# A change to a kernel

A Trainium2 kernel in Tile for eight cores. Each change is traced through the code before it is run; then its result is given, and at the end why.

## The inputs

From the reference program:

~~~python
kernel_name = 'mk_flamingo_gated_d1_seqx_r8_6c934b'
~~~

The reference program's inputs, by name, type and shape, before any split over the cores:

~~~text
x: bfloat16 [16, 128, 256]
ctx_2048: bfloat16 [16, 128, 256]
mask_Bx1x2048_fk1: bfloat16 [16, 1, 256]
g_xattn: bfloat16 [1]
g_ffn: bfloat16 [1]
L0_xattn_Wq: bfloat16 [128, 128]
L0_xattn_bq: bfloat16 [128]
L0_xattn_Wk: bfloat16 [128, 128]
L0_xattn_bk: bfloat16 [128]
L0_xattn_Wv: bfloat16 [128, 128]
L0_xattn_bv: bfloat16 [128]
L0_ffn_W_gate: bfloat16 [16, 256]
L0_ffn_W_qkv: bfloat16 [768, 256]
~~~

## The kernel

This version passes the check below. Lines that stand in the diff are not repeated here, as marked.

~~~python
import math
from concourse import mybir
from concourse.masks import make_identity
F32 = mybir.dt.float32
BF16 = mybir.dt.bfloat16
U32 = mybir.dt.uint32
# ... lines 7 to 12 stand in the diff
        "x": (CORES, None, None),
        "ctx_2048": (CORES, None, None),
        "mask_Bx1x2048_fk1": (CORES, None, None),
    }
def kernel(tc, ins, outs):
    nc = tc.nc
    out = outs[0]
    x, ctx, msk = ins["x"], ins["ctx_2048"], ins["mask_Bx1x2048_fk1"]
    with (
        tc.sbuf_pool(name="const", bufs=1) as cp,
        tc.sbuf_pool(name="work", bufs=2) as wp,
        tc.sbuf_pool(name="probs", bufs=4) as pp,
        tc.psum_pool(name="ps_s", bufs=2) as ps_s,
# ... lines 26 to 64 stand in the diff
            nc.gpsimd.memset(sel[:], 1.0)
            for base, cm in ((0, 1), (width - 1, -1)):
                nc.gpsimd.affine_select(
                    out=sel[:], in_=sel[:], compare_op=ALU.is_ge, fill=0.0, base=base,
                    pattern=[[-width * cm, n], [-width * n * cm, groups]], channel_multiplier=cm,
                )
            m = cp.tile([128, n], F32, name=name)
            nc.vector.tensor_reduce(out=m[:], in_=sel[:], axis=AX.X, op=ALU.add)
            return m
        jmask = band("jmask", 8, 4)
        vmask = band("vmask", 16, 2)
# ... lines 76 to 82 stand in the diff
        nc.gpsimd.iota(iota16[:], pattern=[[1, 16]], base=0, channel_multiplier=0,
                       allow_small_or_imprecise_dtypes=True)
# ... lines 85 to 211 stand in the diff
                for gi in range(2):
                    g = 2 * u.pr + gi
                    nc.tensor.matmul(
                        u.sc[:, gi, 256 * s : 256 * s + 256],
                        lhsT=km[32 * g : 32 * g + 32, u.j, u.b, 128 * s : 128 * s + 128],
                        rhs=q_sb[32 * g : 32 * g + 32, u.b, :], start=True, stop=True,
                    )
        def expo(u):
            u.p = pp.tile([128, 2, 2, 256], BF16, tag="p", name="p")
            nc.scalar.activation(out=u.p[:].rearrange("p g s t -> p (g s t)"),
                                 in_=u.sc[:].rearrange("p g f -> p (g f)"),
                                 func=ACTF.Exp, scale=1.0 / math.sqrt(8.0))
        def values(u):
            if u.j == 0:
                po[u.b, u.pr] = ps_o.tile([128, 2, 8, 9], F32, tag="o", name="po")
            o = po[u.b, u.pr]
            for gi in range(2):
                hl = 4 * gi + u.j
                for tt in range(2):
                    for s in range(2):
                        nc.tensor.matmul(
                            o[:, tt, hl, :], lhsT=u.p[:, gi, s, 128 * tt : 128 * tt + 128],
                            rhs=vT[:, u.b, s, 8 * u.pr + hl, :], start=(s == 0), stop=(s == 1),
# ... lines 235 to 383 stand in the diff
        for i in range(n):
            if i + 1 < n:
                scores(units[i + 1])
            expo(units[i])
            if i > 0:
# ... lines 389 to 405 stand in the diff
~~~

## The check

Each version is built for the chip and then run in the instruction-level simulator with its race detector on. The run must end, and the outputs must be finite and agree with the reference within bounds. A version can fail by a data race, a semaphore race, a deadlock, NaN or inf, wrong values, a read of memory that it has not written, or a refusal by the build. The simulator fills memory that was never written with NaN and refuses most reads of bytes that still belong to an earlier tile. Tile gives a tile its slot at its first write; tiles of one tag take their slots in the order in which the code first writes them, while other ready work may be reordered; a deadlock over slots is found when the kernel is built. The race detector takes semaphore waits and drains, with what follows from them, as order. Queue order serves between TensorE's matmuls and transposes, except in the row-tile case below; on another engine it does not order a compute instruction's write after an earlier compute instruction's read, whatever the distance. It also counts as data races, when nothing orders them, two engines on one PSUM bank and 32-partition quadrant, reads included; two matmuls from different row tiles of one tiling mode into one bank and quadrant; and two Pool instructions in which different Q7 cores both read or both write the same 16 partitions, the cores being counted from each operand's start partition. A wait on an engine's compute instruction covers its earlier compute instructions. Most reads of SBUF or PSUM bytes last written under another tensor's name are refused, padding included.

## Change 1, to the kernel above

~~~diff
--- before.py
+++ after.py
@@ -7,6 +7,7 @@
 ALU = mybir.AluOpType
 ACTF = mybir.ActivationFunctionType
 AX = mybir.AxisListType
+ENG = mybir.EngineType
 CORES = ("core_a", "core_b", "hbm")
 def input_shard_spec():
     return {
@@ -26,39 +27,44 @@
         tc.psum_pool(name="ps_o", bufs=2) as ps_o,
         tc.psum_pool(name="ps_m", bufs=2) as ps_m,
     ):
+        sched = tc.manual_schedule(engines={ENG.PE, ENG.Activation, ENG.DVE, ENG.Pool, ENG.SP})
+        sched.__enter__()
         x_sb = cp.tile([128, 2, 256], BF16, name="x_sb")
         c_sb = cp.tile([128, 2, 256], BF16, name="c_sb")
         w3 = cp.tile([128, 3, 128], BF16, name="w3")
         wqkv = cp.tile([128, 6, 256], BF16, name="wqkv")
         wg = cp.tile([16, 256], BF16, name="wg")
-        rows = cp.tile([1, 3, 128], BF16, name="rows")
-        mrow = cp.tile([1, 4, 128], BF16, name="mrow")
-        grow = cp.tile([1, 2], BF16, name="grow")
+        bvrow = cp.tile([1, 128], BF16, name="bvrow")
+        cbf = cp.tile([128, 8], BF16, name="cbf")
         ident = cp.tile([128, 128], BF16, name="ident")
+        def col(ap):
+            return ap.rearrange("(p a) -> p a", a=1)
+        with nc.allow_non_contiguous_dma(reason="columns"):
+            nc.sync.dma_start(out=x_sb[:, 0, :], in_=x[0])
+            nc.scalar.dma_start(out=w3[:, 1, :], in_=ins["L0_xattn_Wk"][:, :])
+            nc.scalar.dma_start(out=c_sb[:, 0, :], in_=ctx[0])
+            nc.sync.dma_start(out=w3[:, 0, :], in_=ins["L0_xattn_Wq"][:, :])
+            nc.sync.dma_start(out=cbf[:, 0:1], in_=col(ins["L0_xattn_bk"][:]))
+            nc.sync.dma_start(out=cbf[:, 1:2], in_=col(ins["L0_xattn_bq"][:]))
+            nc.scalar.preload_act_table_set("natural_log_exp_and_others")
+            nc.sync.dma_start(out=w3[:, 2, :], in_=ins["L0_xattn_Wv"][:, :])
+            nc.sync.dma_start(out=cbf[:, 2:6], in_=msk[:, :, :].rearrange("b a (s p) -> p (b a s)", p=128))
+            nc.sync.dma_start(out=bvrow[0:1], in_=ins["L0_xattn_bv"][:].rearrange("(a f) -> a f", a=1))
+            nc.sync.dma_start(out=c_sb[:, 1, :], in_=ctx[1])
+            nc.sync.dma_start(out=x_sb[:, 1, :], in_=x[1])
+            nc.sync.dma_start(out=cbf[:, 6:7], in_=col(ins["g_xattn"][:]).to_broadcast([128, 1]))
+            nc.sync.dma_start(out=cbf[:, 7:8], in_=col(ins["g_ffn"][:]).to_broadcast([128, 1]))
+            nc.sync.dma_start(out=wqkv[:], in_=ins["L0_ffn_W_qkv"][:, :].rearrange("(i p) c -> p i c", p=128))
+            nc.sync.dma_start(out=wg[:], in_=ins["L0_ffn_W_gate"][:, :])
         make_identity(nc, ident[:])
-        nc.sync.dma_start(out=x_sb[:, 0, :], in_=x[0])
-        nc.scalar.dma_start(out=w3[:, 1, :], in_=ins["L0_xattn_Wk"][:, :])
-        nc.scalar.dma_start(out=c_sb[:], in_=ctx[:, :, :].rearrange("b c t -> c b t"))
-        nc.scalar.preload_act_table_set("natural_log_exp_and_others")
-        nc.sync.dma_start(out=w3[:, 0, :], in_=ins["L0_xattn_Wq"][:, :])
-        nc.sync.dma_start(out=w3[:, 2, :], in_=ins["L0_xattn_Wv"][:, :])
-        nc.sync.dma_start(out=x_sb[:, 1, :], in_=x[1])
-        def row(ap):
-            return ap.rearrange("(a f) -> a f", a=1)
-        nc.gpsimd.dma_start(out=rows[0:1, 1, :], in_=row(ins["L0_xattn_bk"][:]))
-        nc.gpsimd.dma_start(out=rows[0:1, 0, :], in_=row(ins["L0_xattn_bq"][:]))
-        nc.sync.dma_start(out=mrow[0:1], in_=msk[:, :, :].rearrange("b a (s p) -> a (b s) p", p=128))
-        nc.sync.dma_start(out=rows[0:1, 2, :], in_=row(ins["L0_xattn_bv"][:]))
-        nc.sync.dma_start(out=wqkv[:], in_=ins["L0_ffn_W_qkv"][:, :].rearrange("(i p) c -> p i c", p=128))
-        nc.sync.dma_start(out=wg[:], in_=ins["L0_ffn_W_gate"][:, :])
-        nc.gpsimd.dma_start(out=grow[0:1, 0:1], in_=row(ins["g_xattn"][:]))
-        nc.gpsimd.dma_start(out=grow[0:1, 1:2], in_=row(ins["g_ffn"][:]))
         ones = cp.tile([1, 128], BF16, name="ones")
         nc.vector.memset(ones[:], 1.0)
         eps = cp.tile([128, 1], F32, name="eps")
         nc.vector.memset(eps[:], 1e-5)
         half = cp.tile([128, 1], F32, name="half")
         nc.vector.memset(half[:], -0.5)
+        mcol = cp.tile([128, 1], BF16, name="mcol")
+        nc.vector.memset(mcol[:], 1.0 / 256)
         def band(name, width, n):
             groups = 128 // (width * n)
             sel = cp.tile([128, n, groups], F32, name=name + "_s")
@@ -76,7 +82,7 @@
         neg = cp.tile([128, 128], BF16, name="neg")
         nc.gpsimd.memset(neg[:], 0.0)
         nc.gpsimd.affine_select(
-            out=neg[:], in_=neg[:], compare_op=ALU.is_ge, fill=-1.0e6, base=0,
+            out=neg[:], in_=neg[:], compare_op=ALU.is_ge, fill=-1.0e30, base=0,
             pattern=[[1, 128]], channel_multiplier=-1,
         )
         iota16 = cp.tile([128, 16], F32, name="iota16")
@@ -85,127 +91,133 @@
         vsh = [cp.tile([128, 17], BF16, name=f"vsh{b}") for b in range(2)]
         for b in range(2):
             nc.gpsimd.memset(vsh[b][:], 1.0)
-        def stats(src, key, on_act):
-            st = cp.tile([128, 6], F32, name="st" + key)
-            mv = cp.tile([128, 2], F32, name="mv" + key)
-            rs = cp.tile([128, 1], F32, name="rs" + key)
-            nc.vector.bn_stats(out=st[:], in_=src)
-            nc.vector.bn_aggr(out=mv[:], in_=st[:])
-            if on_act:
-                ln = cp.tile([128, 1], F32, name="ln" + key)
-                nc.scalar.activation(out=ln[:], in_=mv[:, 1:2], func=ACTF.Ln, bias=eps[:])
-                nc.scalar.activation(out=rs[:], in_=ln[:], func=ACTF.Exp, scale=-0.5)
-            else:
-                ve = cp.tile([128, 1], F32, name="ve" + key)
-                nc.vector.tensor_scalar(out=ve[:], in0=mv[:, 1:2], scalar1=1e-5, scalar2=None, op0=ALU.add)
-                nc.gpsimd.tensor_tensor(out=rs[:], in0=ve[:], in1=half[:], op=ALU.pow)
-            return mv, rs
         xn = cp.tile([128, 2, 256], BF16, name="xn")
-        xc = cp.tile([128, 2, 256], F32, name="xc")
         q_sb = cp.tile([128, 2, 256], BF16, name="q_sb")
-        k_sb = cp.tile([128, 2, 256], BF16, name="k_sb")
         km = cp.tile([128, 4, 2, 256], BF16, name="km")
         vT = cp.tile([128, 2, 2, 16, 9], BF16, name="vT")
         w3T = cp.tile([128, 3, 128], BF16, name="w3T")
         cols = cp.tile([128, 8], F32, name="cols")
+        kbias = cp.tile([128, 4], F32, name="kbias")
         gt = cp.tile([128, 2], F32, name="gt")
-        dmask = cp.tile([128, 4, 128], BF16, name="dmask")
-        mean1 = [None, None]
-        mv, rs = stats(x_sb[:, 0, :], "a0", True)
-        mean1[0] = mv
-        nc.vector.tensor_scalar(out=xn[:, 0, :], in0=x_sb[:, 0, :], scalar1=mv[:, 0:1], scalar2=rs[:],
-                                op0=ALU.subtract, op1=ALU.mult)
-        pc = ps_m.tile([128, 8], F32, tag="m", name="pc")
-        for i in (1, 0):
-            nc.tensor.matmul(pc[:, i : i + 1], lhsT=rows[0:1, i, :], rhs=ones[0:1, 0:1], start=True, stop=True)
-        nc.vector.tensor_copy(cols[:, 0:2], pc[:, 0:2])
-        for i in (1, 0, 2):
-            pw = ps_o.tile([128, 128], BF16, tag="o", name="pw")
-            nc.tensor.transpose(pw[:], w3[:, i, :], ident[:])
-            if i == 1:
-                nc.scalar.copy(w3T[:, i, :], pw[:])
-            else:
-                nc.vector.tensor_copy(w3T[:, i, :], pw[:])
-        for b in range(2):
-            pk = ps_m.tile([128, 256], F32, tag="m", name="pk")
-            nc.tensor.matmul(pk[:], lhsT=w3T[:, 1, :], rhs=c_sb[:, b, :], start=True, stop=True)
-            if b == 0:
-                nc.scalar.activation(out=k_sb[:, b, :], in_=pk[:], func=ACTF.Identity, bias=cols[:, 1:2])
-            else:
-                nc.vector.tensor_scalar(out=k_sb[:, b, :], in0=pk[:], scalar1=cols[:, 1:2], scalar2=None, op0=ALU.add)
-                mv, rs = stats(x_sb[:, 1, :], "a1", False)
-                mean1[1] = mv
-                nc.vector.tensor_scalar(out=xn[:, 1, :], in0=x_sb[:, 1, :], scalar1=mv[:, 0:1], scalar2=rs[:],
-                                        op0=ALU.subtract, op1=ALU.mult)
-            pq = ps_m.tile([128, 256], F32, tag="m", name="pq")
-            nc.tensor.matmul(pq[:], lhsT=w3T[:, 0, :], rhs=xn[:, b, :], start=True, stop=True)
-            nc.vector.tensor_scalar(out=q_sb[:, b, :], in0=pq[:], scalar1=cols[:, 0:1], scalar2=None, op0=ALU.add)
-            for j in range(4):
-                nc.vector.tensor_scalar(out=km[:, j, b, :], in0=k_sb[:, b, :], scalar1=jmask[:, j : j + 1],
-                                        scalar2=None, op0=ALU.mult)
-            if b == 0:
-                pc2 = ps_m.tile([128, 8], F32, tag="m", name="pc2")
-                for i in range(4):
-                    nc.tensor.matmul(pc2[:, 2 + i : 3 + i], lhsT=mrow[0:1, i, :], rhs=ones[0:1, 0:1], start=True, stop=True)
-                nc.tensor.matmul(pc2[:, 6:8], lhsT=ones[0:1, 0:128], rhs=grow[0:1, :], start=True, stop=True)
-                nc.vector.tensor_copy(cols[:, 2:8], pc2[:, 2:8])
+        tmg = cp.tile([128, 4], F32, name="tmg")
+        xt_in = cp.tile([128, 2, 2, 128], BF16, name="xt_in")
+        def bn(b):
+            st = cp.tile([128, 6], F32, name=f"st{b}")
+            mv = cp.tile([128, 2], F32, name=f"mv{b}")
+            nc.vector.bn_stats(out=st[:], in_=x_sb[:, b, :])
+            nc.vector.bn_aggr(out=mv[:], in_=st[:])
+            return mv
+        def normed(b, mv, rs):
+            nc.vector.tensor_scalar(out=xn[:, b, :], in0=x_sb[:, b, :], scalar1=mv[:, 0:1], scalar2=rs[:],
+                                    op0=ALU.subtract, op1=ALU.mult)
+        mv0 = bn(0)
+        ln0 = cp.tile([128, 1], F32, name="ln0")
+        rs0 = cp.tile([128, 1], F32, name="rs0")
+        nc.scalar.activation(out=ln0[:], in_=mv0[:, 1:2], func=ACTF.Ln, bias=eps[:])
+        nc.scalar.activation(out=rs0[:], in_=ln0[:], func=ACTF.Exp, scale=-0.5)
+        pw = ps_m.tile([128, 3, 128], BF16, tag="m", name="pw")
+        nc.tensor.transpose(pw[:, 1, :], w3[:, 1, :], ident[:])
+        nc.vector.tensor_copy(w3T[:, 1, :], pw[:, 1, :])
+        nc.tensor.transpose(pw[:, 0, :], w3[:, 0, :], ident[:])
+        nc.vector.tensor_copy(w3T[:, 0, :], pw[:, 0, :])
+        pk0 = ps_o.tile([128, 256], F32, tag="o", name="pk0")
+        nc.tensor.matmul(pk0[:], lhsT=w3T[:, 1, :], rhs=c_sb[:, 0, :], start=True, stop=True)
+        normed(0, mv0, rs0)
+        nc.vector.tensor_copy(cols[:, 0:2], cbf[:, 0:2])
+        nc.vector.tensor_scalar(out=kbias[:], in0=jmask[:], scalar1=cols[:, 0:1], scalar2=None, op0=ALU.mult)
+        pq0 = ps_o.tile([128, 256], F32, tag="o", name="pq0")
+        nc.tensor.matmul(pq0[:], lhsT=w3T[:, 0, :], rhs=xn[:, 0, :], start=True, stop=True)
+        nc.vector.tensor_scalar(out=km[:, 0, 0, :], in0=pk0[:], scalar1=cols[:, 0:1], scalar2=jmask[:, 0:1],
+                                op0=ALU.add, op1=ALU.mult)
+        nc.vector.tensor_scalar(out=q_sb[:, 0, :], in0=pq0[:], scalar1=cols[:, 1:2], scalar2=None, op0=ALU.add)
+        for j in range(1, 4):
+            nc.scalar.activation(out=km[:, j, 0, :], in_=pk0[:], func=ACTF.Identity, bias=kbias[:, j : j + 1],
+                                 scale=jmask[:, j : j + 1])
+        def v_weights():
+            nc.tensor.transpose(pw[:, 2, :], w3[:, 2, :], ident[:])
+            nc.vector.tensor_copy(w3T[:, 2, :], pw[:, 2, :])
+            nc.vector.tensor_copy(cols[:, 2:8], cbf[:, 2:8])
+        def v_project(b):
             pv = ps_m.tile([128, 2, 128], F32, tag="m", name="pv")
             for s in range(2):
                 nc.tensor.matmul(pv[:, s, :], lhsT=c_sb[:, b, 128 * s : 128 * s + 128], rhs=w3T[:, 2, :],
                                  start=True, stop=False)
-                nc.tensor.matmul(pv[:, s, :], lhsT=ones[0:1, 0:128], rhs=rows[0:1, 2, :], start=False, stop=True)
+                nc.tensor.matmul(pv[:, s, :], lhsT=ones[0:1, 0:128], rhs=bvrow[0:1, :], start=False, stop=True)
             for s in range(2):
                 mc = cols[:, 2 + 2 * b + s : 3 + 2 * b + s]
                 nc.vector.tensor_scalar(out=vT[:, b, s, :, 0:8], in0=pv[:, s, :].rearrange("p (h d) -> p h d", d=8),
                                         scalar1=mc, scalar2=None, op0=ALU.mult)
                 nc.gpsimd.tensor_copy(vT[:, b, s, :, 8], mc.to_broadcast([128, 16]))
-        nc.scalar.activation(out=gt[:], in_=cols[:, 6:8], func=ACTF.Exp, scale=2.0)
-        nc.vector.tensor_scalar(out=gt[:], in0=gt[:], scalar1=1.0, scalar2=None, op0=ALU.add)
-        nc.vector.reciprocal(gt[:], gt[:])
-        nc.vector.tensor_scalar(out=gt[:], in0=gt[:], scalar1=-2.0, scalar2=1.0, op0=ALU.mult, op1=ALU.add)
-        for i in range(4):
-            nc.gpsimd.tensor_scalar(out=dmask[:, i, :], in0=ident[:], scalar1=cols[:, 2 + i : 3 + i],
-                                    scalar2=1.0, op0=ALU.mult, op1=ALU.mult)
-        for b in range(2):
-            nc.vector.tensor_scalar(out=xc[:, b, :], in0=x_sb[:, b, :], scalar1=mean1[b][:, 0:1], scalar2=None,
-                                    op0=ALU.subtract)
-        wT = cp.tile([128, 2, 784], BF16, name="wT")
-        def ffn_weights():
-            ws = cp.tile([128, 6], F32, name="ws")
-            nc.vector.tensor_reduce(out=ws[:], in_=wqkv[:], axis=AX.X, op=ALU.add)
-            wgs = cp.tile([16, 1], F32, name="wgs")
-            nc.vector.tensor_reduce(out=wgs[:], in_=wg[:], axis=AX.X, op=ALU.add)
-            nc.vector.tensor_scalar(out=ws[:], in0=ws[:], scalar1=-1.0 / 256, scalar2=None, op0=ALU.mult)
-            nc.vector.tensor_scalar(out=wgs[:], in0=wgs[:], scalar1=-1.0 / 256, scalar2=None, op0=ALU.mult)
-            wc = cp.tile([128, 6, 256], BF16, name="wc")
-            wgc = cp.tile([16, 256], BF16, name="wgc")
+        def gates():
+            nc.scalar.activation(out=gt[:], in_=cols[:, 6:8], func=ACTF.Exp, scale=2.0)
+            nc.vector.tensor_scalar(out=gt[:], in0=gt[:], scalar1=1.0, scalar2=None, op0=ALU.add)
+            nc.vector.reciprocal(gt[:], gt[:])
+            nc.vector.tensor_scalar(out=gt[:], in0=gt[:], scalar1=-2.0, scalar2=1.0, op0=ALU.mult, op1=ALU.add)
+            nc.vector.tensor_scalar(out=tmg[:], in0=cols[:, 2:6], scalar1=gt[:, 0:1], scalar2=None, op0=ALU.mult)
+        rs1 = cp.tile([128, 1], F32, name="rs1")
+        def norm1():
+            mv1 = bn(1)
+            ve = cp.tile([128, 1], F32, name="ve")
+            nc.vector.tensor_scalar(out=ve[:], in0=mv1[:, 1:2], scalar1=1e-5, scalar2=None, op0=ALU.add)
+            nc.gpsimd.tensor_tensor(out=rs1[:], in0=ve[:], in1=half[:], op=ALU.pow)
+            return mv1
+        def qk1(mv1):
+            normed(1, mv1, rs1)
+            pk = ps_m.tile([128, 256], F32, tag="m", name="pk1")
+            nc.tensor.matmul(pk[:], lhsT=w3T[:, 1, :], rhs=c_sb[:, 1, :], start=True, stop=True)
+            pq = ps_m.tile([128, 256], F32, tag="m", name="pq1")
+            nc.tensor.matmul(pq[:], lhsT=w3T[:, 0, :], rhs=xn[:, 1, :], start=True, stop=True)
+            for j in range(4):
+                nc.vector.tensor_scalar(out=km[:, j, 1, :], in0=pk[:], scalar1=cols[:, 0:1], scalar2=jmask[:, j : j + 1],
+                                        op0=ALU.add, op1=ALU.mult)
+            nc.vector.tensor_scalar(out=q_sb[:, 1, :], in0=pq[:], scalar1=cols[:, 1:2], scalar2=None, op0=ALU.add)
+        def x_transposes():
+            pt = ps_m.tile([128, 2, 2, 128], BF16, tag="m", name="ptx")
+            for b in range(2):
+                for ct in range(2):
+                    nc.tensor.transpose(pt[:, b, ct, :], x_sb[:, b, 128 * ct : 128 * ct + 128], ident[:])
+            nc.vector.tensor_copy(xt_in[:], pt[:])
+        wT = cp.tile([128, 2, 785], BF16, name="wT")
+        ws = cp.tile([128, 6], F32, name="ws")
+        wgs = cp.tile([16, 1], F32, name="wgs")
+        wc = cp.tile([128, 6, 256], BF16, name="wc")
+        wgc = cp.tile([16, 256], BF16, name="wgc")
+        def fw_sums(a):
+            nc.vector.tensor_reduce(out=ws[:, 2 * a : 2 * a + 2], in_=wqkv[:, 2 * a : 2 * a + 2, :], axis=AX.X, op=ALU.add)
+            nc.vector.tensor_scalar(out=ws[:, 2 * a : 2 * a + 2], in0=ws[:, 2 * a : 2 * a + 2], scalar1=-1.0 / 256,
+                                    scalar2=None, op0=ALU.mult)
+            if a == 0:
+                nc.vector.tensor_reduce(out=wgs[:], in_=wg[:], axis=AX.X, op=ALU.add)
+                nc.vector.tensor_scalar(out=wgs[:], in0=wgs[:], scalar1=-1.0 / 256, scalar2=None, op0=ALU.mult)
+                nc.gpsimd.tensor_scalar(out=wgc[:], in0=wg[:], scalar1=wgs[:], scalar2=None, op0=ALU.add)
+                nc.vector.memset(wT[:, :, 784:785], 1.0 / 256)
+            for i in (2 * a, 2 * a + 1):
+                nc.gpsimd.tensor_scalar(out=wc[:, i, :], in0=wqkv[:, i, :], scalar1=ws[:, i : i + 1], scalar2=None,
+                                        op0=ALU.add)
+        def fw_transposes(ct):
+            pt = ps_m.tile([128, 1024], BF16, tag="m", name="pt")
             for i in range(6):
-                nc.vector.tensor_scalar(out=wc[:, i, :], in0=wqkv[:, i, :], scalar1=ws[:, i : i + 1], scalar2=None,
-                                        op0=ALU.add)
-            nc.vector.tensor_scalar(out=wgc[:], in0=wg[:], scalar1=wgs[:], scalar2=None, op0=ALU.add)
-            for ct in range(2):
-                pt = ps_m.tile([128, 1024], BF16, tag="m", name="pt")
-                for i in range(6):
-                    nc.tensor.transpose(pt[:, 128 * i : 128 * i + 128], wc[:, i, 128 * ct : 128 * ct + 128], ident[:])
-                nc.tensor.transpose(pt[:, 768:784], wgc[:, 128 * ct : 128 * ct + 128], ident[0:16, 0:16])
-                nc.vector.tensor_copy(wT[:, ct, 0:256].rearrange("p (f g e) -> p f g e", f=2, g=4),
-                                      pt[:, 0:256].rearrange("p (g f e) -> p f g e", f=2, g=4))
-                nc.vector.tensor_copy(wT[:, ct, 256:768].rearrange("p (a d h) -> p a d h", a=2, d=16),
-                                      pt[:, 256:768].rearrange("p (a h d) -> p a d h", a=2, d=16))
-                nc.vector.tensor_copy(wT[:, ct, 768:784], pt[:, 768:784])
+                nc.tensor.transpose(pt[:, 128 * i : 128 * i + 128], wc[:, i, 128 * ct : 128 * ct + 128], ident[:])
+            nc.tensor.transpose(pt[:, 768:784], wgc[:, 128 * ct : 128 * ct + 128], ident[0:16, 0:16])
+            nc.vector.tensor_copy(wT[:, ct, 0:256].rearrange("p (f g e) -> p f g e", f=2, g=4),
+                                  pt[:, 0:256].rearrange("p (g f e) -> p f g e", f=2, g=4))
+            nc.vector.tensor_copy(wT[:, ct, 256:768].rearrange("p (a d h) -> p a d h", a=2, d=16),
+                                  pt[:, 256:768].rearrange("p (a h d) -> p a d h", a=2, d=16))
+            nc.vector.tensor_copy(wT[:, ct, 768:784], pt[:, 768:784])
         every = [cp.tile([128, 8, 256], BF16, name=f"every{b}") for b in range(2)]
         mine = [cp.tile([128, 256], BF16, name=f"mine{b}") for b in range(2)]
-        class Unit:
+        class Box:
             pass
         units = []
         for b in range(2):
             for pr in range(2):
                 for j in range(4):
-                    u = Unit()
+                    u = Box()
                     u.b, u.pr, u.j = b, pr, j
                     units.append(u)
         po = {}
         at = [cp.tile([128, 2, 16, 8], BF16, name=f"at{b}") for b in range(2)]
+        xT = [cp.tile([128, 2, 128], BF16, name=f"xT{b}") for b in range(2)]
         def scores(u):
             u.sc = ps_s.tile([128, 2, 512], F32, tag="s", name="sc")
             for s in range(2):
@@ -235,149 +247,176 @@
                         )
             if u.j == 3:
                 rc = wp.tile([128, 2, 8], F32, tag="rc", name="rc")
+                hs = slice(8 * u.pr, 8 * u.pr + 8)
                 nc.vector.reciprocal(rc[:], o[:, :, :, 8])
-                nc.vector.tensor_tensor(out=at[u.b][:, :, 8 * u.pr : 8 * u.pr + 8, :], in0=o[:, :, :, 0:8],
+                nc.vector.tensor_tensor(out=rc[:], in0=rc[:],
+                                        in1=tmg[:, 2 * u.b : 2 * u.b + 2].unsqueeze(2).to_broadcast([128, 2, 8]), op=ALU.mult)
+                nc.vector.tensor_tensor(out=at[u.b][:, :, hs, :], in0=o[:, :, :, 0:8],
                                         in1=rc[:].unsqueeze(3).to_broadcast([128, 2, 8, 8]), op=ALU.mult)
-        class Ffn:
-            pass
-        def f_residual(f):
-            b = f.b
+                cs = slice(64 * u.pr, 64 * u.pr + 64)
+                nc.vector.tensor_tensor(out=xT[u.b][:, :, cs], in0=at[u.b][:, :, hs, :].rearrange("p t h d -> p t (h d)"),
+                                        in1=xt_in[:, u.b, :, cs], op=ALU.add)
+        ff = [Box(), Box()]
+        def f_gate(b):
+            f = ff[b]
+            sq = cp.tile([128, 2, 128], BF16, name=f"sq{b}")
+            if b == 1:
+                nc.scalar.activation(out=sq[:], in_=xT[b][:], func=ACTF.Square)
+            else:
+                nc.gpsimd.tensor_tensor(out=sq[:], in0=xT[b][:], in1=xT[b][:], op=ALU.mult)
+            f.pg = ps_m.tile([128, 18], F32, tag="m", name="pg")
+            for ct in range(2):
+                nc.tensor.matmul(f.pg[:, 0:17], lhsT=xT[b][:, ct, :], rhs=wT[:, ct, 768:785], start=(ct == 0), stop=(ct == 1))
+            f.pkv = ps_o.tile([128, 2, 16, 16], F32, tag="o", name="pkv")
+            def kv(a):
+                for ct in range(2):
+                    nc.tensor.matmul(f.pkv[:, a].rearrange("p d h -> p (d h)"), lhsT=xT[b][:, ct, :],
+                                     rhs=wT[:, ct, 256 + 256 * a : 512 + 256 * a], start=(ct == 0), stop=(ct == 1))
+            kv(0)
+            for ct in range(2):
+                nc.tensor.matmul(f.pg[:, 17:18], lhsT=sq[:, ct, :], rhs=mcol[:], start=(ct == 0), stop=(ct == 1))
+            f.pq = ps_m.tile([128, 256], F32, tag="m", name="pqn")
+            for ct in range(2):
+                nc.tensor.matmul(f.pq[:], lhsT=xT[b][:, ct, :], rhs=wT[:, ct, 0:256], start=(ct == 0), stop=(ct == 1))
+            kv(1)
+        def f_pick(b):
+            f = ff[b]
+            m8 = cp.tile([128, 8], F32, name=f"m8{b}")
+            nc.vector.max(out=m8[:], in_=f.pg[:, 0:16])
+            i8 = cp.tile([128, 8], U32, name=f"i8{b}")
+            nc.vector.max_index(out=i8[:], in_max=m8[:], in_values=f.pg[:, 0:16])
+            f.ind = cp.tile([128, 16], BF16, name=f"ind{b}")
+            nc.vector.tensor_scalar(out=f.ind[:], in0=iota16[:], scalar1=i8[:, 0:1], scalar2=None, op0=ALU.is_equal)
+            st = cp.tile([128, 2], F32, name=f"s2{b}")
+            nc.vector.tensor_copy(st[:], f.pg[:, 16:18])
+            nv = cp.tile([128, 1], F32, name=f"nv{b}")
+            nc.vector.scalar_tensor_tensor(out=nv[:], in0=st[:, 0:1], scalar=st[:, 0:1], in1=st[:, 1:2],
+                                           op0=ALU.mult, op1=ALU.subtract)
+            ln = cp.tile([128, 1], F32, name=f"lnf{b}")
+            f.rs = cp.tile([128, 1], F32, name=f"rsf{b}")
+            nc.scalar.activation(out=ln[:], in_=nv[:], func=ACTF.Ln, bias=eps[:], scale=-1.0)
+            nc.scalar.activation(out=f.rs[:], in_=ln[:], func=ACTF.Exp, scale=-0.5)
+            qn = cp.tile([128, 256], BF16, name=f"qn{b}")
+            f.qn = qn
+            if b == 1:
+                nc.scalar.copy(qn[:], f.pq[:])
+            indb = f.ind[:].unsqueeze(1).to_broadcast([128, 16, 16])
+            f.indb = indb
+            ksel = cp.tile([128, 16, 16], BF16, name=f"ksel{b}")
+            ks = cp.tile([128, 16], BF16, name=f"ks{b}")
+            nc.vector.tensor_tensor(out=ksel[:], in0=f.pkv[:, 0], in1=indb, op=ALU.mult)
+            with nc.allow_low_precision(reason="one nonzero term"):
+                nc.vector.tensor_reduce(out=ks[:], in_=ksel[:], axis=AX.X, op=ALU.add)
+            ksr = cp.tile([128, 8, 16], BF16, name=f"ksr{b}")
+            nc.vector.tensor_copy(ksr[:], ks[:].unsqueeze(1).to_broadcast([128, 8, 16]))
+            f.ksr = ksr
+            f.dr = cp.tile([128, 128], BF16, name=f"dr{b}")
+            nc.vector.tensor_scalar(out=f.dr[:], in0=ident[:], scalar1=f.rs[:], scalar2=None, op0=ALU.mult)
+            if b == 0:
+                nc.vector.tensor_copy(qn[:], f.pq[:])
+            f.m8 = m8
+        def f_heads(b):
+            f = ff[b]
+            pks = ps_m.tile([128, 128], BF16, tag="m", name="pks")
+            nc.tensor.transpose(pks[:], f.ksr[:].rearrange("p r d -> p (r d)"), ident[:])
+            f.ksT = cp.tile([128, 128], BF16, name=f"ksT{b}")
+            nc.vector.tensor_copy(f.ksT[:], pks[:])
+            pqT = ps_m.tile([128, 2, 128], F32, tag="m", name="pqT")
+            for hf in range(2):
+                nc.tensor.matmul(pqT[:, hf, :], lhsT=f.qn[:, 128 * hf : 128 * hf + 128], rhs=f.dr[:], start=True, stop=True)
+            f.qT = cp.tile([128, 2, 2, 128], BF16, name=f"qT{b}")
+            for v in range(2):
+                if b == 1 and v == 1:
+                    nc.scalar.activation(out=f.qT[:, v], in_=pqT[:], func=ACTF.Copy, scale=vmask[:, v : v + 1])
+                else:
+                    nc.vector.tensor_scalar(out=f.qT[:, v], in0=pqT[:], scalar1=vmask[:, v : v + 1], scalar2=None,
+                                            op0=ALU.mult)
+            f.rs4 = cp.tile([128, 1], F32, name=f"rs4{b}")
+            nc.vector.tensor_scalar(out=f.rs4[:], in0=f.rs[:], scalar1=0.25, scalar2=None, op0=ALU.mult)
+            f.ng = cp.tile([128, 1], F32, name=f"ng{b}")
+            nc.vector.tensor_scalar(out=f.ng[:], in0=f.m8[:, 0:1], scalar1=-1.0, scalar2=f.rs[:], op0=ALU.mult, op1=ALU.mult)
+        def f_share(b):
+            f = ff[b]
+            eg = cp.tile([128, 16], F32, name=f"eg{b}")
+            se = cp.tile([128, 1], F32, name=f"se{b}")
+            nc.scalar.activation(out=eg[:], in_=f.lg[:], func=ACTF.Exp, bias=f.ng[:], scale=f.rs[:], accum_out=se[:])
+            vsel = cp.tile([128, 16, 16], F32, name=f"vsel{b}")
+            vs = cp.tile([128, 16], F32, name=f"vs{b}")
+            nc.vector.tensor_tensor(out=vsel[:], in0=f.pkv[:, 1], in1=f.indb, op=ALU.mult)
+            nc.vector.tensor_reduce(out=vs[:], in_=vsel[:], axis=AX.X, op=ALU.add)
+            t1 = cp.tile([128, 1], F32, name=f"t1{b}")
+            nc.vector.reciprocal(t1[:], se[:])
+            nc.vector.tensor_scalar(out=t1[:], in0=t1[:], scalar1=f.rs[:], scalar2=gt[:, 1:2], op0=ALU.mult, op1=ALU.mult)
+            nc.vector.tensor_scalar(out=vsh[b][:, 0:16], in0=vs[:], scalar1=t1[:], scalar2=None, op0=ALU.mult)
+        def f_save(b):
+            f = ff[b]
+            f.lg = cp.tile([128, 16], F32, name=f"lgs{b}")
+            nc.vector.tensor_copy(f.lg[:], f.pg[:, 0:16])
+        def f_residual(b):
+            f = ff[b]
             px = ps_m.tile([128, 256], F32, tag="m", name="px")
             for tt in range(2):
                 nc.tensor.matmul(px[:, 128 * tt : 128 * tt + 128], lhsT=at[b][:, tt].rearrange("p h d -> p (h d)"),
-                                 rhs=dmask[:, 2 * b + tt, :], start=True, stop=True)
-            f.xb = cp.tile([128, 256], BF16, name=f"xb{b}")
-            nc.vector.scalar_tensor_tensor(out=f.xb[:], in0=px[:], scalar=gt[:, 0:1], in1=xc[:, b, :],
-                                           op0=ALU.mult, op1=ALU.add)
-            pxt = ps_m.tile([128, 2, 128], BF16, tag="m", name="pxt")
-            for ct in range(2):
-                nc.tensor.transpose(pxt[:, ct, :], f.xb[:, 128 * ct : 128 * ct + 128], ident[:])
-            f.xT = cp.tile([128, 2, 128], BF16, name=f"xT{b}")
-            f.mv, f.rs = stats(f.xb[:], f"b{b}", b == 1)
-            if b == 1:
-                nc.scalar.copy(f.xT[:], pxt[:])
-            else:
-                nc.vector.tensor_copy(f.xT[:], pxt[:])
+                                 rhs=ident[:], start=True, stop=True)
             f.x1 = cp.tile([128, 256], F32, name=f"x1{b}")
-            nc.vector.scalar_tensor_tensor(out=f.x1[:], in0=px[:], scalar=gt[:, 0:1], in1=xc[:, b, :],
-                                           op0=ALU.mult, op1=ALU.add)
-        def f_project(f):
-            b = f.b
-            f.pg = ps_m.tile([128, 16], F32, tag="m", name="pg")
-            for ct in range(2):
-                nc.tensor.matmul(f.pg[:], lhsT=f.xT[:, ct, :], rhs=wT[:, ct, 768:784], start=(ct == 0), stop=(ct == 1))
-            f.pkv = ps_o.tile([128, 2, 16, 16], F32, tag="o", name="pkv")
-            for a in range(2):
-                for ct in range(2):
-                    nc.tensor.matmul(f.pkv[:, a].rearrange("p d h -> p (d h)"), lhsT=f.xT[:, ct, :],
-                                     rhs=wT[:, ct, 256 + 256 * a : 512 + 256 * a], start=(ct == 0), stop=(ct == 1))
-            m8 = cp.tile([128, 8], F32, name=f"m8{b}")
-            nc.vector.max(out=m8[:], in_=f.pg[:])
-            i8 = cp.tile([128, 8], U32, name=f"i8{b}")
-            nc.vector.max_index(out=i8[:], in_max=m8[:], in_values=f.pg[:])
-            f.ind = cp.tile([128, 16], BF16, name=f"ind{b}")
-            nc.vector.tensor_scalar(out=f.ind[:], in0=iota16[:], scalar1=i8[:, 0:1], scalar2=None, op0=ALU.is_equal)
-            ng = cp.tile([128, 1], F32, name=f"ng{b}")
-            nc.vector.tensor_scalar(out=ng[:], in0=m8[:, 0:1], scalar1=-1.0, scalar2=f.rs[:], op0=ALU.mult, op1=ALU.mult)
-            eg = cp.tile([128, 16], F32, name=f"eg{b}")
-            f.se = cp.tile([128, 1], F32, name=f"se{b}")
-            nc.scalar.activation(out=eg[:], in_=f.pg[:], func=ACTF.Exp, bias=ng[:], scale=f.rs[:], accum_out=f.se[:])
-        def f_select(f):
-            b = f.b
-            dr = cp.tile([128, 128], BF16, name=f"dr{b}")
-            nc.vector.tensor_scalar(out=dr[:], in0=ident[:], scalar1=f.rs[:], scalar2=None, op0=ALU.mult)
-            kv = cp.tile([128, 2, 16, 16], BF16, name=f"kv{b}")
-            ksel = cp.tile([128, 2, 16, 16], BF16, name=f"ksel{b}")
-            ks = cp.tile([128, 16], BF16, name=f"ks{b}")
-            vs = cp.tile([128, 16], F32, name=f"vs{b}")
-            indb = f.ind[:].unsqueeze(1).to_broadcast([128, 16, 16])
-            for a in range(2):
-                if b == 1:
-                    nc.scalar.copy(kv[:, a], f.pkv[:, a])
-                    src = kv[:, a]
-                else:
-                    src = f.pkv[:, a]
-                nc.vector.tensor_tensor(out=ksel[:, a], in0=src, in1=indb, op=ALU.mult)
-                if a == 0:
-                    with nc.allow_low_precision(reason="one nonzero term"):
-                        nc.vector.tensor_reduce(out=ks[:], in_=ksel[:, a], axis=AX.X, op=ALU.add)
-            pks = ps_m.tile([128, 128], F32, tag="m", name="pks")
-            ksr = cp.tile([128, 8, 16], BF16, name=f"ksr{b}")
-            nc.vector.tensor_copy(ksr[:], ks[:].unsqueeze(1).to_broadcast([128, 8, 16]))
-            nc.tensor.matmul(pks[:], lhsT=ksr[:].rearrange("p r d -> p (r d)"), rhs=dr[:], start=True, stop=True)
-            f.ksT = cp.tile([128, 128], BF16, name=f"ksT{b}")
-            nc.vector.tensor_copy(f.ksT[:], pks[:])
-            pxn = ps_m.tile([128, 2, 128], F32, tag="m", name="pxn")
-            for ct in range(2):
-                nc.tensor.matmul(pxn[:, ct, :], lhsT=f.xb[:, 128 * ct : 128 * ct + 128], rhs=dr[:], start=True, stop=True)
-            xnT = cp.tile([128, 2, 128], BF16, name=f"xnT{b}")
-            if b == 1:
-                nc.scalar.copy(xnT[:], pxn[:])
-            else:
-                nc.vector.tensor_copy(xnT[:], pxn[:])
-            pq = ps_m.tile([128, 2, 128], F32, tag="m", name="pq2")
-            for hf in range(2):
-                for ct in range(2):
-                    nc.tensor.matmul(pq[:, hf, :], lhsT=wT[:, ct, 128 * hf : 128 * hf + 128], rhs=xnT[:, ct, :],
-                                     start=(ct == 0), stop=(ct == 1))
-            f.qT = cp.tile([128, 2, 2, 128], BF16, name=f"qT{b}")
-            for v in range(2):
-                if b == 1:
-                    nc.scalar.activation(out=f.qT[:, v], in_=pq[:], func=ACTF.Copy, scale=vmask[:, v : v + 1])
-                else:
-                    nc.vector.tensor_scalar(out=f.qT[:, v], in0=pq[:], scalar1=vmask[:, v : v + 1], scalar2=None,
-                                            op0=ALU.mult)
-            nc.vector.tensor_reduce(out=vs[:], in_=ksel[:, 1], axis=AX.X, op=ALU.add)
-            t1 = cp.tile([128, 1], F32, name=f"t1{b}")
-            nc.vector.reciprocal(t1[:], f.se[:])
-            nc.vector.tensor_scalar(out=t1[:], in0=t1[:], scalar1=f.rs[:], scalar2=gt[:, 1:2], op0=ALU.mult, op1=ALU.mult)
-            nc.vector.tensor_scalar(out=vsh[b][:, 0:16], in0=vs[:], scalar1=t1[:], scalar2=None, op0=ALU.mult)
-        def f_scores(f, u):
-            sc = ps_s.tile([128, 2, 512], F32, tag="s", name="sf")
+            nc.vector.tensor_tensor(out=f.x1[:], in0=px[:], in1=x_sb[:, b, :], op=ALU.add)
+        def f_scores(b, u):
+            f = ff[b]
+            f.sc = ps_s.tile([128, 2, 512], F32, tag="s", name="sf")
             for gi in range(2):
-                nc.tensor.matmul(sc[:, gi, :], lhsT=ident[:],
+                nc.tensor.matmul(f.sc[:, gi, :], lhsT=ident[:],
                                  rhs=neg[:].unsqueeze(1).to_broadcast([128, 4, 128]), start=True, stop=True)
             for v in range(2):
                 for gi in range(2):
                     g = 2 * u + gi
-                    nc.tensor.matmul(sc[:, gi, 256 * v : 256 * v + 256],
+                    nc.tensor.matmul(f.sc[:, gi, 256 * v : 256 * v + 256],
                                      lhsT=f.ksT[32 * g : 32 * g + 32, :],
                                      rhs=f.qT[32 * g : 32 * g + 32, v].rearrange("p a q -> p (a q)"),
                                      start=False, stop=True, skip_group_check=True)
+            return f.sc
+        def f_exp(b, sc):
+            f = ff[b]
             p = pp.tile([128, 2, 2, 2, 128], BF16, tag="p", name="pf")
             nc.scalar.activation(out=p[:].rearrange("p g v a q -> p (g v a q)"),
-                                 in_=sc[:].rearrange("p g f -> p (g f)"), func=ACTF.Exp, scale=0.25)
-            f.p[u] = p
-        def f_values(f, u):
-            b = f.b
+                                 in_=sc[:].rearrange("p g f -> p (g f)"), func=ACTF.Exp, scale=f.rs4[:])
+            return p
+        def f_values(b, u, p):
+            f = ff[b]
             py = ps_o.tile([128, 8, 17], F32, tag="o", name="py")
             for gi in range(2):
                 for hf in range(2):
                     for v in range(2):
                         hl = 4 * gi + 2 * hf + v
-                        nc.tensor.matmul(py[:, hl, :], lhsT=f.p[u][:, gi, v, hf, :], rhs=vsh[b][:], start=True, stop=True)
+                        nc.tensor.matmul(py[:, hl, :], lhsT=p[:, gi, v, hf, :], rhs=vsh[b][:], start=True, stop=True)
             ry = wp.tile([128, 8], F32, tag="ry", name="ry")
             nc.vector.reciprocal(ry[:], py[:, :, 16])
             y = wp.tile([128, 8, 16], F32, tag="y", name="y")
             nc.vector.tensor_tensor(out=y[:], in0=py[:, :, 0:16], in1=ry[:].unsqueeze(2).to_broadcast([128, 8, 16]),
                                     op=ALU.mult)
             cs = slice(128 * u, 128 * u + 128)
-            nc.vector.scalar_tensor_tensor(out=mine[b][:, cs], in0=f.x1[:, cs], scalar=mean1[b][:, 0:1],
-                                           in1=y[:].rearrange("p h d -> p (h d)"), op0=ALU.add, op1=ALU.add)
+            nc.vector.tensor_tensor(out=mine[b][:, cs], in0=f.x1[:, cs], in1=y[:].rearrange("p h d -> p (h d)"), op=ALU.add)
         def gather(b):
             with tc.collective(replica_groups=[list(range(8))], shared_outs=[every[b][:]], sems=1) as cc:
                 (recv,) = cc.sems
                 inc = cc.remote_dma_broadcast_einops(every[b][:], mine[b][:], remote_sem=recv, repeat="R p f -> S p R f")
                 cc.wait_inc(recv, inc, acquire=[every[b][:]])
             nc.sync.dma_start(out=out[:, :, :].rearrange("(r k) p f -> k p r f", k=2)[b], in_=every[b][:])
-        ff = [Ffn(), Ffn()]
-        for b in range(2):
-            ff[b].b, ff[b].p = b, {}
+        box = Box()
+        def do_norm1():
+            box.mv1 = norm1()
         after = {
-            2: [lambda: ffn_weights()],
-            9: [lambda: f_residual(ff[0])],
-            11: [lambda: f_project(ff[0])],
-            12: [lambda: f_select(ff[0])],
+            0: [v_weights, lambda: v_project(0)],
+            1: [gates, do_norm1],
+            2: [lambda: v_project(1), lambda: qk1(box.mv1)],
+            3: [x_transposes, lambda: fw_sums(0)],
+            4: [lambda: fw_sums(1)],
+            5: [lambda: fw_sums(2)],
+            7: [lambda: fw_transposes(0)],
+            8: [lambda: fw_transposes(1)],
+            9: [lambda: f_gate(0)],
+            10: [lambda: f_save(0), lambda: f_pick(0)],
+            11: [lambda: f_heads(0)],
+            12: [lambda: f_share(0), lambda: f_residual(0)],
         }
         n = len(units)
         scores(units[0])
@@ -389,17 +428,25 @@
                 values(units[i - 1])
             for fn in after.get(i, ()):
                 fn()
+        s00 = f_scores(0, 0)
+        p00 = f_exp(0, s00)
         values(units[n - 1])
-        f_residual(ff[1])
-        f_project(ff[1])
-        f_scores(ff[0], 0)
-        f_select(ff[1])
-        f_scores(ff[0], 1)
-        f_values(ff[0], 0)
-        f_values(ff[0], 1)
+        f_gate(1)
+        s01 = f_scores(0, 1)
+        f_save(1)
+        f_pick(1)
+        f_heads(1)
+        p01 = f_exp(0, s01)
+        f_values(0, 0, p00)
+        s10 = f_scores(1, 0)
+        p10 = f_exp(1, s10)
+        s11 = f_scores(1, 1)
+        f_share(1)
+        f_values(0, 1, p01)
+        p11 = f_exp(1, s11)
+        f_residual(1)
+        f_values(1, 0, p10)
+        f_values(1, 1, p11)
+        sched.__exit__(None, None, None)
         gather(0)
-        f_scores(ff[1], 0)
-        f_scores(ff[1], 1)
-        f_values(ff[1], 0)
-        f_values(ff[1], 1)
         gather(1)
~~~

### Trace

1. The diff in order.
 - Top: adds `ENG`.
 - Prologue: enters `tc.manual_schedule` on five engines. `rows`, `mrow` and `grow` become `bvrow` and `cbf`. DMAs are re-laid, `make_identity` moves after them, and `mcol` is new.
 - Mask: the `neg` fill becomes -1.0e30.
 - Setup: `k_sb`, `xc`, `dmask` go; `kbias`, `tmg`, `xt_in` come. `pw` (ps_m) holds three transposes; `pk0` and `pq0` sit in ps_o. The rest becomes functions. `wT` widens to 785.
 - values(): gate and mask fold into `rc`, and `xT` is built by addition.
 - FFN: `f_gate`, `f_pick`, `f_heads`, `f_share`, `f_save`, `f_residual`, with tags m, o, s, p.
 - `after` table and tail: new order, schedule exit, then both gathers.

2. Input bytes. `cols[:, 0:2]` copies `cbf[:, 0:2]`, written by the bk and bq DMAs. `cols[:, 2:8]` copies `cbf[:, 2:8]`: 2:6 from `msk`, 6 and 7 from the two gates. Every column has a writer. The mask view `p (b a s)` gives column 2b+s because a has size 1, matching `mc = cols[:, 2 + 2 * b + s ...]`. The bias order is swapped, so the readers matter: `kbias` and `km` use `cols[:, 0:1]` (bk) and q uses `cols[:, 1:2]` (bq). They match.

3. Is km the same quantity on both engines? DVE computes (pk+bk)*jmask; ScalarE computes pk*jmask + jmask*bk through `scale=jmask`, `bias=kbias`. They are equal. DVE and ScalarE both read `pk0`, one bank, which would be a collision if they overlapped. Tile serializes any same-bank pair of two engines within a tensor, so the reads are ordered. The same holds for `pqT` in `f_heads(1)` (v=0 DVE, v=1 ScalarE), and for PE writing `pw[:, 0]` while DVE reads `pw[:, 1]`.

4. Tag m, two banks, in first-write order: pw, pv(0), pv(1), pk1, pq1, ptx, pt, pt, pg0, pqn0, pks, pqT, px, then pg1, pqn1, pks, pqT, px.
 - `pw` stays alive until `v_weights` at i=0; meanwhile only pv(0) is wanted, and it has the other slot. pv(1) at i=2 follows pw's last copy.
 - pk1 needs pv(0)'s readers and pq1 needs pv(1)'s; both precede on DVE.
 - pks at i=11 needs pg0 free. Late readers would be a problem, but `f_save(0)` at i=10 copies the logits to `lg`, `f_share` reads `f.lg`, and the max, max_index and `st` reads are all in `f_pick`.
 - pqT needs pqn0, freed by the `qn` copy in `f_pick`.
 - The second round has the same shape: `f_save(1)` and `f_pick(1)` precede `f_heads(1)`.

5. Tag o: pk0, pq0, po00, po01, po10 (i=9), pkv0 (i=9), po11 (i=13), pkv1, py four times. pkv0 takes po01's bank, released by values(7) at i=8. po11 takes po10's, released by values(11) at i=12. pkv1 needs pkv0's last read, the `vsel` multiply in `f_share(0)` at i=12. py(0,0) takes po11's bank after values(15). py(0,1) takes py(0,0)'s bank, last read in `f_values(0, 0, p00)`. py(1,0) needs pkv1, last read in `f_share(1)`, which is written before `f_values(1, 0, p10)`. No slot waits on a later line.

6. Tag s is two tiles of two banks, so PSUM totals 4+2+2 = 8 banks. s00 needs expo(14); s01 needs expo(15); s10 needs p00's exponential; s11 needs `p01`. ScalarE order at the tail is p00, gate work for b=1, p01, p10, `eg`, p11. PE order is s00, values(15), f_gate(1), s01, heads(1), py00, s10, s11, py01, px, py10, py11.

7. Could fixed engine order close a cycle there? p01 stands behind `qT[:, 1]` on ScalarE, which needs pqT on PE after s01: earlier work. py00 needs p00 and `vsh[0]` (i=12). p10 needs s10, after py00. `eg` needs `ng` from `f_heads(1)`. DVE `t1` waits for `se`, behind p10, which needs PE up to s10 and `rs4` from `f_heads(1)`; s10 needs `qT` and `ksT`, both before `t1` on DVE. Everything points backwards. Loop check, i=1: values(0) needs vT(0) from after[0]. i=4: values(3) needs `tmg` (i=1) and `xt_in` (i=3). i=7: scores(8) needs km for b=1 (i=2). i=9: `f_gate(0)` needs wT, filled at i=7, 8 and column 784 at i=3. The last trip, i=15, issues no scores.

8. Attention algebra. `at` now holds o*mask*gate/sum; `tmg` is mask column times gate at the same t partition the old `dmask` scaled. `xT[:, ct, 64*pr..]` adds `xt_in`, the transpose of x: both are feature t on partitions, channel on the free axis. `px` through plain `ident` plus `x_sb` gives the residual; the removed mean subtract and later add cancel.

9. FFN algebra. The weight rows are centred, so uncentred `xT` gives the same products. pg column 16 is xT·(1/256), the mean; column 17 is the mean square through `mcol`. `nv` is mean² - msq, and Ln with scale -1 and bias eps takes var+eps. `f_exp` scales by `rs4` per partition; partitions there are keys, since lhsT is `ksT`, so unscaled k is normalised there, and q is normalised by `dr`. The largest logit becomes -max*rs in `ng`, matching `scale=f.rs[:]`.

10. Does -1e30 spoil anything? `ident` times it sums only zeros beside it; times rs4 (at most about 316*0.25) it remains finite and exp gives 0. The diagonal stays unmasked, so the sum in column 16 of py is positive.

11. Accumulation bits. `pg[:, 17:18]` starts a new group in pg's bank, and the PSUM page says that clears bits over the whole bank; but group 0:17 had its second matmul already, and only bits are cleared. pkv's two halves are likewise sequential: kv(0) ends before kv(1) starts.

12. Operand legality. GpSimd gets only SBUF operands: `sq` from `xT`, `wc` from `wqkv`. Transposes write bf16 tiles from bf16 inputs with even contiguous runs. `ksel` has one PSUM input. `wT[:, 1]` starts at 1570 bytes, a multiple of 2, which is legal for bf16. The bf16 `tensor_reduce` stays in `allow_low_precision`; column DMAs lie in `allow_non_contiguous_dma`. Square, Ln and Exp tables are placed where needed.

13. Gathers: both follow the schedule exit, each with its own `recv` and `every[b]`, and `mine[b]` is fully written by u=0 and u=1. The order is the same on every core.

14. Weighing: no fault was found. The riskiest new access is DVE and ScalarE reading `pk0` in one bank, closed by Tile's same-bank ordering on that tile. The slot chain closes through `f_save` and `f_share(1)` preceding `f_values(1, 0, p10)`. What remains is numeric: top-1 choice from uncentred bf16, and builder rules for `manual_schedule` that are not printed. The forecast is a pass.

Verdict before the run: it passes the check (chance of passing: 77 in 100).

### Result

The version passed the check.

## Why change 1 passed

A near version deadlocked:

~~~text
concourse.bass_interp.DeadlockException: Deadlock detected!
Tile xT0_220 (needed by I-356, InstTensorTensor from kernel.py::257) is waiting for a slot of tag 'xT0' (without tag= or offset=, a tile's tag is its name) of pool 'const' (bufs=1); all of that tag's slots are held by xT0_182.
If the tiles on a line above must be live at the same time, raise bufs= for their tag or give some of them another tag.
Core 0, ins I-357, InstTensorReduce from kernel.py::186 deadlocked waiting for instruction I-356, InstTensorTensor from kernel.py::257 to start in instruction I-357
[cut]
~~~

From that version to this one:

~~~diff
--- before.py
+++ after.py
@@ -101,5 +101,5 @@
         gt = cp.tile([128, 2], F32, name="gt")
         tmg = cp.tile([128, 4], F32, name="tmg")
-        xT0 = cp.tile([128, 2, 2, 128], BF16, name="xT0")
+        xt_in = cp.tile([128, 2, 2, 128], BF16, name="xt_in")
         def bn(b):
             st = cp.tile([128, 6], F32, name=f"st{b}")
@@ -177,5 +177,5 @@
                 for ct in range(2):
                     nc.tensor.transpose(pt[:, b, ct, :], x_sb[:, b, 128 * ct : 128 * ct + 128], ident[:])
-            nc.vector.tensor_copy(xT0[:], pt[:])
+            nc.vector.tensor_copy(xt_in[:], pt[:])
         wT = cp.tile([128, 2, 785], BF16, name="wT")
         ws = cp.tile([128, 6], F32, name="ws")
@@ -256,5 +256,5 @@
                 cs = slice(64 * u.pr, 64 * u.pr + 64)
                 nc.vector.tensor_tensor(out=xT[u.b][:, :, cs], in0=at[u.b][:, :, hs, :].rearrange("p t h d -> p t (h d)"),
-                                        in1=xT0[:, u.b, :, cs], op=ALU.add)
+                                        in1=xt_in[:, u.b, :, cs], op=ALU.add)
         ff = [Box(), Box()]
         def f_gate(b):
@@ -340,5 +340,4 @@
             eg = cp.tile([128, 16], F32, name=f"eg{b}")
             se = cp.tile([128, 1], F32, name=f"se{b}")
-            lg = cp.tile([128, 16], F32, name=f"lg{b}")
             nc.scalar.activation(out=eg[:], in_=f.lg[:], func=ACTF.Exp, bias=f.ng[:], scale=f.rs[:], accum_out=se[:])
             vsel = cp.tile([128, 16, 16], F32, name=f"vsel{b}")
~~~

The easiest place to break is slots in the `const` pool. It has `bufs=1`, and the message states the deciding rule: a tile without `tag=` or `offset=` uses its name as its tag. Two live tiles with one name therefore compete for one slot.

Change 1 adds the transposed input and a list named by `name=f"xT{b}"`, whose first entry is `xT0`. This version names the transposed input `name="xt_in"`, so each has its own slot.

The near version called it `xT0`. `nc.vector.tensor_copy(xT0[:], pt[:])` takes the slot as `xT0_182`. The first addition into `xT[0]`, in `values` for unit 3, then needs the slot as `xT0_220`. That addition itself reads the old tile through `in1=xT0[:, u.b, :, cs]`, and so do the additions for later units, so the slot cannot be freed first. The message names the tag, both tiles and an `InstTensorTensor` at kernel.py::257, which the hunk that begins at line 256 shows to be this addition. I-357, a `InstTensorReduce`, stands behind it, which fits `fw_sums(1)` following `values(units[3])` at i=4.

Dropping the unused `lg` tile is inert: it was never written, so it took no slot, and the logits used are in `lgs{b}`.

The trace in hindsight. Step 7 is false in one detail: it puts `qT` before `t1` on DVE, but for b=1 `qT[:, 1]` is written on ScalarE. That write stands ahead of `p01` and `p10` in ScalarE's order, so the conclusion that no cycle closes still holds. The forecast rested on the PSUM slot walk in steps 4 to 6 and the engine order in step 7, which otherwise recount correctly: 4+2+2 = 8 banks, and `py(1,0)` gets its slot after the `vsel` read in `f_share(1)`. The gap is that tags were followed only for m, o and s. Names in the `const` pool, where the near version failed, were never compared, and step 14 ranked `pk0` as the riskiest access instead. Step 14 left the unprinted rules of `manual_schedule` and the top-1 choice from uncentred bf16 open; the pass settles both for this check only, not for the chip.

To carry over. When a change adds tiles to a pool with `bufs=1`, expand every f-string name and compare it with the other names, since without `tag=` or `offset=` a tile's tag is its name; two tiles of one tag that must be live together then deadlock unless `bufs=` is raised for their tag or one of them is given another tag.
